# A change to a kernel

A Trainium2 kernel in raw Bass. Each change is traced through the code before it is run; then its result is given, and at the end why.

## The inputs

From the reference program:

~~~python
kernel_name = 'mk_hybrid_d1_jaxref_r8_a5a37f'
~~~

The reference program's inputs, by name, type and shape:

~~~text
L0_attn_a_x: float32 [4, 1024, 128]
L0_attn_a_cos: float32 [256, 128]
L0_attn_a_sin: float32 [256, 128]
L0_attn_a_Wq: float32 [128, 1024]
L0_attn_a_Wk: float32 [128, 3072]
L0_attn_a_Wv: float32 [128, 3072]
L0_attn_a_Wb: float32 [128, 24]
L0_attn_a_Wa: float32 [128, 8]
L0_attn_a_A_log: float32 [8]
L0_attn_a_dt_bias: float32 [8]
L0_attn_a_conv_q: float32 [1024, 4]
L0_attn_a_conv_k: float32 [3072, 4]
L0_attn_a_conv_v: float32 [3072, 4]
L0_attn_a_Wg: float32 [128, 1024]
L0_attn_a_rms_weight: float32 [128]
L0_attn_a_Wo: float32 [1024, 128]
L0_attn_b_ln_g: float32 [128]
L0_attn_b_ln_b: float32 [128]
L0_attn_b_Wx: float32 [128, 128]
L0_attn_b_Ww: float32 [128, 128]
L0_attn_b_bw: float32 [128]
L0_attn_b_Wk: float32 [128, 128]
L0_attn_b_Wv: float32 [128, 128]
L0_attn_b_Wr: float32 [128, 128]
L0_attn_b_Wo: float32 [128, 128]
L0_ffn_router_W: float32 [128, 15]
L0_ffn_router_b: float32 [15]
L0_ffn_sW1: float32 [128, 128]
L0_ffn_sb1: float32 [128]
L0_ffn_sW2: float32 [128, 128]
L0_ffn_sb2: float32 [128]
L0_ffn_eW1: float32 [15, 128, 128]
L0_ffn_eb1: float32 [15, 128]
L0_ffn_eW2: float32 [15, 128, 128]
L0_ffn_eb2: float32 [15, 128]
~~~

## The kernel

This version passes the check below. Parts that the changes do not touch are left out, as marked.

~~~python
import math
from contextlib import ExitStack
import numpy as np
import concourse.bass as bass
from concourse import mybir
F32 = mybir.dt.float32
BF16 = mybir.dt.bfloat16
ALU = mybir.AluOpType
ACT = mybir.ActivationFunctionType
AX = mybir.AxisListType
B, T, D = 4, 1024, 128
NTOK = B * T
NH, NHH, TAPS = 8, 3, 4
# ... lines 14 to 21 left out
TILE = 512
NT = NTOK // TILE
E_N, TOPK = 15, 3
# ... lines 25 to 58 left out
def need(eng, sem, n):
    if n >= 0:
        eng.wait_ge(sem, n + 1)
def prologue(nc, g, fetch):
    NC = T // TC
    QB = NTOK // 128 // B
    with ExitStack() as ctx:
        new_sem = semaphores(nc, ctx)
        sb = lambda n, s: ctx.enter_context(nc.sbuf_tensor("p_" + n, s, F32))
# ... lines 68 to 77 left out
        DEEP = 4
        gm = sb("gm", [128, DEEP, NC, TC])
        ex = g.ex
        pair = [ctx.enter_context(nc.psum_tensor(f"p_pair{i}", [128, 2, TILE], F32)) for i in range(2)]
# ... lines 82 to 89 left out
        raw_mm, x_ev, hat_mm, xn_ev, ga_mm = (sem(n) for n in ("raw_mm", "x_ready", "hat_mm", "xn_ready", "ga_mm"))
# ... lines 91 to 100 left out
        def _(sp):
            src = d["x"].rearrange("b t d -> (b t) d").rearrange("(j p) d -> p j d", p=128)
            sp.dma_start(g.ident[:, :], d["c_ident"]).then_inc(ld_id, 16)
# ... lines 104 to 134 left out
        def _(pe):
            def turn(dst, src, q, sem):
                for a in range(2):
                    for k in range(4):
                        last = nc.tensor.transpose(dst[:, a, 128 * k:128 * k + 128], src[:, QB * q + 4 * a + k, :], g.ident[:, :])
# ... lines 140 to 144 left out
            def hat(q):
                pe.wait_ge(hat_ev, q + 1)
                need(pe, xn_ev, 2 * q - 1)
                turn(HAT, xh, q, hat_mm)
            def gates(q):
                pe.wait_ge(xn_ev, 2 * q + 2)
# ... lines 151 to 161 left out
            gates(0)
            hat(2)
            gates(1)
            gates(2)
            hat(3)
            gates(3)
# ... lines 168 to 172 left out
            for h in range(NH):
                pe.wait_ge(gm_ev, h + 1)
                need(pe, ex_ev, h - 2)
                for a in range(2):
                    last = nc.tensor.matmul(GE[h % 2][:, a, :], after_bd[:, :], gm[:, h % DEEP, 16 * a:16 * (a + 1), :], start=True, stop=True)
                last.then_inc(ge_mm, 1)
        @block.scalar
        def _(act):
            def keep_x(q):
                for a in range(2):
                    act.wait_ge(raw_mm, 2 * q + a + 1)
                    nc.scalar.activation(g.xT[:, q, TILE * a:TILE * (a + 1)], RAW[:, a, :], ACT.Copy).then_inc(x_ev, 1)
            def square(q):
                act.wait_ge(cent_ev, q + 1)
                for j in range(QB * q, QB * (q + 1)):
                    last = nc.scalar.activation(sq[:, j, :], xh[:, j, :], ACT.Square, accum_out=var[:, j:j + 1])
                last.then_inc(sq_ev, 1)
            def keep_xn(q):
                for a in range(2):
                    act.wait_ge(hat_mm, 2 * q + a + 1)
                    nc.scalar.activation(g.xn[:, q, PAD + TILE * a:PAD + TILE * (a + 1)], HAT[:, a, :], ACT.Copy).then_inc(xn_ev, 1)
            for q in range(B):
                square(q)
                keep_x(q)
                if q >= 2:
                    keep_xn(q - 2)
            keep_xn(B - 2)
            keep_xn(B - 1)
            act.wait_ge(min_ev, 1)
            nc.scalar.activation(e[:, :, :], e[:, :, :], ACT.Exp).then_inc(e_ev, 1)
            act.wait_ge(w_in, 16 * 7)
            nc.scalar.activation(small[:, 2, :], small[:, 1, :], ACT.Exp).then_inc(al_ev, 1)
# ... lines 205 to 211 left out
            nc.scalar.activation(gx[:, :, :], GD[:, :, :], ACT.Exp).then_inc(gx_ev, 1)
            for h in range(NH):
                act.wait_ge(ge_mm, h + 1)
                nc.scalar.activation(ex[:, h, :], GE[h % 2][:, :, :].rearrange("p a x -> p (a x)"), ACT.Exp).then_inc(ex_ev, 1)
# ... lines 216 to 232 left out
        def _(dve):
# ... lines 234 to 265 left out
            bias = small[:, 0, :].unsqueeze(2).broadcast_to([128, NH, NC])
            nc.vector.tensor_tensor(z[:, :, :], GA[:, :, NHH * NH:32].rearrange("p c h -> p h c"), bias, ALU.add).then_inc(z_ev, 1)
# ... lines 268 to 291 left out
            def sums(h):
                if h == NH:
                    return
                need(dve, ge_mm, h - DEEP)
                nc.vector.tensor_tensor(gm[:, h % DEEP, :, :], gt[:, h, :].unsqueeze(2).broadcast_to([128, NC, TC]), upto, ALU.mult).then_inc(gm_ev, 1)
            dve.wait_ge(gt_ev, 1)
            for h in range(DEEP - 1):
                sums(h)
            for h in range(NH):
# ... lines 301 to 303 left out
                if h + DEEP - 1 < NH:
                    sums(h + DEEP - 1)
def delta_attention(nc, g):
# ... lines 307 to 313 left out
    with ExitStack() as ctx:
        new_sem = semaphores(nc, ctx)
        sb = lambda n, s, dt=F32: ctx.enter_context(nc.sbuf_tensor(n, s, dt))
# ... lines 317 to 354 left out
        S, Sg = two("S", [128, B, 128]), sb("Sg", [128, B, 128])
# ... lines 356 to 361 left out
        PP, TG = [pb(f"PP{i}", [128, TILE]) for i in range(2)], pb("TG", [128, U, 128])
        ZW, RA, RB, SD = pb("ZW", [128, U, 64]), pb("RA", [128, B, 128]), pb("RB", [128, B, 128]), pb("SD", [128, TILE])
# ... lines 364 to 901 left out
        def _(pe):
# ... lines 903 to 994 left out
            def ktr(N, hf):
# ... lines 996 to 1004 left out
                for u in units_of(hf):
                    last = nc.tensor.transpose(TG[:, u, :], kq[N % 2][:, u, :], g.ident[:, :])
# ... lines 1007 to 1011 left out
                    need(pe, ap_ev[hf], N - 1)
                else:
                    need(pe, kr_ev[hf], N)
                    need(pe, ksum_ev[hf], N)
                for u in units_of(hf):
                    last = mm(gram_bank(N, hf)[0:R, u % HU, :], kq[N % 2][:, u, 0:R], kq[N % 2][:, u, :], start=True, stop=True)
                last.then_inc(gram_mm[hf], 1)
            def vtr(N, hf):
                if not live(N):
                    return
                need(pe, vsilu_ev, N)
                need(pe, ap_ev[hf], last_of(N + BACK - 1))
                need(pe, vr_ev[hf], N - 1)
                for u in units_of(hf):
                    last = nc.tensor.transpose(TG[0:R, u, :], vt[:, u, :], g.ident[:, :])
                last.then_inc(vtr_mm[hf], 1)
            def zm(N):
                if not live(N):
                    return
                pe.wait_ge(ld_da[N % 2], 3 * uses(N))
                need(pe, yev_ev, N - 1)
                for u in range(U):
                    last = mm(ZW[0:64, u, :], apkB[N % 2][:, u, :], Dd[N % 2][:, u, :], start=True, stop=True)
                last.then_inc(zm_mm, 1)
            def wm(N):
                if not live(N):
                    return
                need(pe, zev_ev, N)
                pe.wait_ge(ld_y[N % 2], 3 * uses(N))
                for u in range(U):
                    last = mm(ZW[0:64, u, :], Zt[:, u, :], Yf[N % 2][:, u, BLK:R], start=True, stop=True)
                last.then_inc(wm_mm, 1)
            def m3(N):
                if not live(N):
                    return
                need(pe, w12_ev, N)
                for u in range(U):
                    last = mm(ZW[0:32, u, 32:64], Zt[:, u, 0:32], Yf[N % 2][:, u, 64:96], start=True, stop=True)
                last.then_inc(m3_mm, 1)
            def ot(N):
                if not live(N):
                    return
                need(pe, osb_ev, N)
                for cc in range(NCC):
                    last = nc.tensor.transpose(ot_ps[:, cc * 128:(cc + 1) * 128], osb[:, cc, :], g.ident[:, :])
                last.then_inc(ot_mm, 1)
            def out(N):
                if not live(N):
                    return
                need(pe, og_ev, N)
                mm(SD[:, 0:256], wo[N // KSTEPS % 2][:, :], og[:, :], start=True, stop=True).then_inc(out_mm, 1)
            for f in range(NF):
                r, c = f - BACK - 1, f - BACK
                v_tile(c, 0)
                v_tile(c, 1)
                ktr(f - 1, 1)
                ks(r, 0)
                ktr(f - 1, 0)
                zm(c)
                ot(r - 1)
                w_(r, 0)
                v_tile(c, 2)
                out(r - 1)
                gate_tile(c)
                sr(r, 0)
                k_tile(f, 1)
                o_(r, 0)
                k_tile(f, 0)
                wm(c)
                ks(r, 1)
                gram(f - 1, 0)
                k_tile(f, 2)
                w_(r, 1)
                gram(f - 1, 1)
                k_tile(f, 3)
                o_(r, 1)
                m3(c)
                vtr(c, 1)
                vtr(c, 0)
                sr(r, 1)
# ... lines 1092 to 1097 stand in the diff
        sb = lambda n, s: ctx.enter_context(nc.sbuf_tensor(tag + n, s, F32))
        pb = lambda n: ctx.enter_context(nc.psum_tensor(tag + n, [128, TILE], F32))
        sem = lambda n: new_sem(tag + n)
        per_e = lambda n: [sem(f"{n}{e}") for e in range(NE)]
        w1, w2 = sb("w1", [128, NE, 128]), sb("w2", [128, NE, 128])
        b1, b2 = sb("b1", [128, NE]), sb("b2", [NE, 128])
        rw, rb = sb("rw", [128, E_N]), sb("rb", [128, E_N])
        rows = sb("rows", [128, 2, 4, 128])
        sq = sb("sq", [128, 4, 128])
        nm, var, rs = (sb(n, [128, 2, 4]) for n in ("nm", "var", "rs"))
        mhalf = sb("mhalf", [128, 4])
        xo = sb("xo", [128, 2, 4, 128])
        lg = sb("lg", [128, 4, NE])
        mx, den = sb("mx", [128, 4]), sb("den", [128, 4])
        p20, m20 = sb("p20", [128, 4, 20]), sb("m20", [128, 4, 20])
        top = sb("top", [128, 4, 8])
        held = sb("held", [128, 2])
# ... lines 1115 to 1121 stand in the diff
        py = [pb(f"py{i}") for i in range(2)]
        pl, pt, pr = pb("pl"), pb("pt"), pb("pr")
        turn_bank = lambda n: (py[1] if n == 1 else pr)[:, :].rearrange("p (a d) -> p a d", a=4)
        rows_mm, sum_ev, mean_ev, cent_ev, sq_ev, ve_ev, rs_ev, hat_ev, hat_mm, xn_ev, mhalf_ev = (
            sem(n) for n in ("rows_mm", "row_sum", "row_mean", "centred", "squared", "var_eps", "root", "normed", "hat_mm", "xn_ready", "mhalf"))
        st_mm, st_ev, stored = sem("store_mm"), sem("store_rows"), [sem(f"stored{i}") for i in range(2)]
        h_mm, relu, hs_ev, y_mm = (per_e(n) for n in ("h_mm", "relu", "scaled_h", "y_mm"))
        lg_mm, bias_ev, mx_ev, sub_ev, exp_ev, den_ev, rden_ev, p_ev, top_ev, topf_ev, m_ev, cw_ev, ct_mm, ct_ev, acc_ev = (
            sem(n) for n in ("logit_mm", "biased", "max_ready", "sub_ready", "exp_ready", "den_ready", "rden_ready", "p_ready",
                             "top_ready", "top3_ready", "match_ready", "cw_ready", "ct_mm", "cwt_ready", "acc_ready"))
        zeroed, router_in, w1_in, w2_in, gates_out = (sem(n) for n in ("zeroed", "router_in", "w1_in", "w2_in", "gates_out"))
        gates_in = [[sem(f"gates_in{p}_{k}") for k in range(len(GROUPS))] for p in range(2)]
        block = ctx.enter_context(nc.Block())
        d = g.dram
        x_of = lambda i: g.xT[:, i // 2, TILE * (i % 2):TILE * (i % 2 + 1)]
        xn_of = lambda i: g.xn[:, i // 2, PAD + TILE * (i % 2):PAD + TILE * (i % 2 + 1)]
        @block.sync
        def _(sp):
            sp.dma_start(rw[:, :], d["router_W"], allow_slow_non_contiguous=True).then_inc(router_in, 16)
            sp.dma_start(rb[:, :], d["router_b"].partition_broadcast(128)).then_inc(router_in, 16)
            sp.dma_start(w1[:, 0:E_N, :], d["eW1"].rearrange("e d h -> d e h")).then_inc(w1_in, 16)
            sp.dma_start(w1[:, E_N, :], d["sW1"]).then_inc(w1_in, 16)
            sp.dma_start(b1[:, 0:E_N], d["eb1"].rearrange("e h -> h e"), allow_slow_non_contiguous=True).then_inc(w1_in, 16)
            sp.dma_start(b1[:, E_N:NE], d["sb1"].unsqueeze(1), allow_slow_non_contiguous=True).then_inc(w1_in, 16)
            sp.dma_start(w2[:, 0:E_N, :], d["eW2"].rearrange("e d h -> d e h")).then_inc(w2_in, 16)
            sp.dma_start(w2[:, E_N, :], d["sW2"]).then_inc(w2_in, 16)
            sp.dma_start(b2[0:E_N, :], d["eb2"]).then_inc(w2_in, 16)
            sp.dma_start(b2[E_N:NE, :], d["sb2"].unsqueeze(0)).then_inc(w2_in, 16)
            for n in range(NT):
                sp.wait_ge(ct_ev, n + 1)
                sp.dma_start(gates_d[n % 2], cwt[n % 2][0:E_N, :]).then_inc(gates_out, 16)
                sp.wait_ge(gates_out, 16 * (n + 1))
                need(sp, hs_ev[E_N - 1], n - 2)
                for k, (a, b) in enumerate(GROUPS):
                    sp.dma_start(gates[n % 2][:, a:b, :], gates_d[n % 2, a:b].partition_broadcast(128)).then_inc(gates_in[n % 2][k], 16)
        @block.tensor
        def _(pe):
            mm = nc.tensor.matmul
            def rows_of(n):
                if n >= NT:
# ... lines 1162 to 1167 stand in the diff
            def hat(n):
                if n >= NT:
                    return
                pe.wait_ge(hat_ev, n + 1)
                for a in range(4):
                    end = nc.tensor.transpose(turn_bank(n)[:, a, :], rows[:, n % 2, a, :], g.ident[:, :])
                end.then_inc(hat_mm, 1)
            def r_lg(n):
                if n == 0:
                    pe.wait_ge(router_in, 32)
                pe.wait_ge(xn_ev, n + 1)
                need(pe, bias_ev, n - 1)
                for a in range(4):
                    end = mm(pt[:, a * NE:a * NE + E_N], xn_of(n)[:, a * 128:(a + 1) * 128], rw[:, :], start=True, stop=True)
# ... lines 1182 to 1188 stand in the diff
                end.then_inc(st_mm, 1)
            def r_ct(n):
                pe.wait_ge(cw_ev, n + 1)
                need(pe, ct_ev, n - 1)
                for a in range(4):
                    end = nc.tensor.transpose(pl[0:NE, a * 128:(a + 1) * 128], cw[:, a, :], g.ident[:, :])
# ... lines 1195 to 1201 stand in the diff
                if e >= WIDE:
                    pe.wait_ge(relu[e - WIDE], n + 1)
                else:
                    need(pe, relu[NE + e - WIDE], n - 1)
                mm(ph[(n * NE + e) % WIDE][:, :], w1[:, e, :], xn_of(n), start=True, stop=True).then_inc(h_mm[e], 1)
            rows_of(0)
            rows_of(1)
            hat(0)
# ... lines 1210 to 1225 stand in the diff
                        rows_of(n + 2)
                    if e == 11:
                        hat(n + 2)
                    if n + 1 < NT:
                        if e == 0:
                            r_lg(n + 1)
                        if e == 7:
                            r_ct(n + 1)
                    if last and n and e == 14:
                        store_turn(n - 1)
            if last:
                store_turn(NT - 1)
        @block.scalar
        def _(act):
            def square(n):
                if n >= NT:
                    return
                act.wait_ge(cent_ev, n + 1)
                need(act, sq_ev, n - 1)
                for a in range(4):
                    end = nc.scalar.activation(sq[:, a, :], rows[:, n % 2, a, :], ACT.Square, accum_out=var[:, n % 2, a:a + 1])
                end.then_inc(sq_ev, 1)
            def keep_xn(n):
                if n >= NT:
                    return
                act.wait_ge(hat_mm, n + 1)
                nc.scalar.activation(xn_of(n).rearrange("p (a d) -> p a d", a=4), turn_bank(n), ACT.Copy).then_inc(xn_ev, 1)
            def keep_out(n):
                act.wait_ge(st_mm, n + 1)
                if n >= 2:
                    act.wait_ge(stored[n % 2], 16 * (n // 2))
                nc.scalar.activation(xo[:, n % 2, :, :], turn_bank(0), ACT.Copy).then_inc(st_ev, 1)
                act.wait_ge(st_ev, n + 1)
                dst = d["out"].rearrange("b t d -> (b t) d")[TILE * n:TILE * (n + 1), :].rearrange("(a p) d -> p a d", p=128)
                nc.scalar.dma_start(dst, xo[:, n % 2, :, :]).then_inc(stored[n % 2], 16)
# ... lines 1261 to 1266 stand in the diff
            keep_xn(1)
            r_exp(0)
            act.wait_ge(w1_in, 64)
# ... lines 1270 to 1290 stand in the diff
        @block.gpsimd
        def _(pool):
            nc.gpsimd.memset(mhalf[:, :], -0.5).then_inc(mhalf_ev, 1)
            pool.wait_ge(mhalf_ev, 1)
            for n in range(NT):
                pool.wait_ge(ve_ev, n + 1)
                need(pool, hat_ev, n - 2)
                nc.gpsimd.tensor_tensor(rs[:, n % 2, :], var[:, n % 2, :], mhalf[:, :], ALU.pow).then_inc(rs_ev, 1)
        @block.vector
        def _(dve):
            spread = lambda t, n: t[:, n % 2, :].unsqueeze(2).broadcast_to([128, 4, 128])
            def centre(n):
                if n >= NT:
                    return
                dve.wait_ge(rows_mm, n + 1)
                need(dve, mean_ev, n - 2)
                nc.vector.tensor_reduce(nm[:, n % 2, :], turn_bank(n), AX.X, ALU.add).then_inc(sum_ev, 1)
                dve.wait_ge(sum_ev, n + 1)
                nc.vector.tensor_scalar(nm[:, n % 2, :], nm[:, n % 2, :], -1.0 / D, None, ALU.mult).then_inc(mean_ev, 1)
                dve.wait_ge(mean_ev, n + 1)
                need(dve, hat_mm, n - 2)
                nc.vector.tensor_tensor(rows[:, n % 2, :, :], turn_bank(n), spread(nm, n), ALU.add).then_inc(cent_ev, 1)
            def var_eps(n):
                if n >= NT:
                    return
                dve.wait_ge(sq_ev, n + 1)
                nc.vector.tensor_scalar(var[:, n % 2, :], var[:, n % 2, :], 1.0 / D, 1e-5, ALU.mult, ALU.add).then_inc(ve_ev, 1)
            def norm(n):
                if n >= NT:
                    return
                dve.wait_ge(rs_ev, n + 1)
                nc.vector.tensor_tensor(rows[:, n % 2, :, :], rows[:, n % 2, :, :], spread(rs, n), ALU.mult).then_inc(hat_ev, 1)
            def r_sub(n):
                dve.wait_ge(lg_mm, n + 1)
                if n == 0:
                    dve.wait_ge(router_in, 32)
                need(dve, p_ev, n - 1)
                v = lg[:, :, 0:E_N]
                nc.vector.tensor_tensor(v, pt[:, 0:4 * NE].rearrange("p (a e) -> p a e", e=NE)[:, :, 0:E_N], rb[:, :].unsqueeze(1).broadcast_to([128, 4, E_N]), ALU.add).then_inc(bias_ev, 1)
                dve.wait_ge(bias_ev, n + 1)
                nc.vector.tensor_reduce(mx[:, :], v, AX.X, ALU.max).then_inc(mx_ev, 1)
                dve.wait_ge(mx_ev, n + 1)
                nc.vector.tensor_tensor(v, v, mx[:, :].unsqueeze(2).broadcast_to([128, 4, E_N]), ALU.subtract).then_inc(sub_ev, 1)
            def r_top(n):
                dve.wait_ge(exp_ev, n + 1)
                nc.vector.tensor_reduce(den[:, :], lg[:, :, 0:E_N], AX.X, ALU.add).then_inc(den_ev, 1)
                dve.wait_ge(den_ev, n + 1)
                nc.vector.reciprocal(den[:, :], den[:, :]).then_inc(rden_ev, 1)
                dve.wait_ge(rden_ev, n + 1)
                nc.vector.tensor_tensor(p20[:, :, 0:E_N], lg[:, :, 0:E_N], den[:, :].unsqueeze(2).broadcast_to([128, 4, E_N]), ALU.mult).then_inc(p_ev, 1)
                dve.wait_ge(p_ev, n + 1)
                nc.vector.memset(held[:, 0:1], 0.0)
                for a in range(4):
                    end = nc.vector.max(top[:, a, :], p20[:, a, :])
                end.then_inc(top_ev, 1)
                dve.wait_ge(top_ev, n + 1)
                nc.vector.memset(top[:, :, TOPK:8], -1.0).then_inc(topf_ev, 1)
                dve.wait_ge(topf_ev, n + 1)
                nc.vector.memset(held[:, 1:2], 0.0)
                for a in range(4):
                    end = nc.vector.match_replace(m20[:, a, :], top[:, a, :], p20[:, a, :], -2.0)
                end.then_inc(m_ev, 1)
                dve.wait_ge(m_ev, n + 1)
                need(dve, ct_mm, n - 1)
                nc.vector.scalar_tensor_tensor(cw[:, :, 0:E_N], m20[:, :, 0:E_N], -1.5, p20[:, :, 0:E_N], ALU.is_lt, ALU.mult).then_inc(cw_ev, 1)
            def r_cwt(n):
                dve.wait_ge(ct_mm, n + 1)
                need(dve, y_mm[0], n - 2)
                if n >= 2:
                    dve.wait_ge(gates_out, 16 * (n - 1))
                nc.vector.tensor_copy(cwt[n % 2][:, :], pl[0:NE, :]).then_inc(ct_ev, 1)
            nc.vector.memset(p20[:, :, :], -1.0)
            nc.vector.memset(cw[:, :, :], 1.0).then_inc(zeroed, 1)
            dve.wait_ge(zeroed, 1)
            centre(0)
            centre(1)
            var_eps(0)
            norm(0)
            var_eps(1)
            norm(1)
            r_sub(0)
            r_top(0)
            def add(n):
                dve.wait_ge(y_mm[NE - 1], n + 1)
                nc.vector.tensor_tensor(x_of(n), py[n % 2][:, :], x_of(n), ALU.add).then_inc(acc_ev, 1)
            r_cwt(0)
            for n in range(NT):
                for e in range(NE):
                    if n and e == 2:
                        add(n - 1)
                    dve.wait_ge(relu[e], n + 1)
                    if e >= DEEP:
                        dve.wait_ge(y_mm[e - DEEP], n + 1)
                    else:
                        need(dve, y_mm[NE + e - DEEP], n - 1)
# ... lines 1386 to 1394 stand in the diff
                        var_eps(n + 2)
                    if e == 10:
                        norm(n + 2)
                    if n + 1 < NT:
                        if e == 2:
                            r_sub(n + 1)
                        if e == 5:
                            r_top(n + 1)
                        if e == 8:
                            r_cwt(n + 1)
            add(NT - 1)
def decay_attention(nc, g):
    NG = NTOK // 128
    NGB = NG // B
    LV = 7
    MASKED, W = 7, 64
    with ExitStack() as ctx:
        new_sem = semaphores(nc, ctx)
        sb = lambda n, s: ctx.enter_context(nc.sbuf_tensor("b_" + n, s, F32))
        sem = lambda n: new_sem("b_" + n)
        w = sb("w", [128, 6, 128])
        bw, neg_bw = sb("bw", [128, 1]), sb("neg_bw", [128, 1])
        gain = sb("gain", [128, 2])
        masks = sb("masks", [128, MASKED, W])
        bmask = sb("bmask", [128, 128])
        F, rF, kB = (sb(n, [128, NTOK]) for n in ("F", "rF", "kB"))
        V = sb("V", [128, NG, 128])
        Pc = sb("Pc", [128, NG, 2, W])
        loaded, gain_in = sem("loaded"), sem("gain_in")
        d = g.dram
        loads = [(w[:, i, :], d["b_" + n]) for i, n in enumerate(("Wx", "Ww", "Wk", "Wv", "Wr", "Wo"))] + [
            (bw[:, :], d["b_bw"].unsqueeze(1)), (masks[:, :, :].rearrange("p a b -> p (a b)"), d["c_bmasks"]), (bmask[:, :], d["c_bdiag"])]
        def fetch(sp):
            sp.dma_start(gain[:, 0:1], d["b_ln_g"].unsqueeze(1)).then_inc(gain_in, 16)
            sp.dma_start(gain[:, 1:2], d["b_ln_b"].unsqueeze(1)).then_inc(gain_in, 16)
            for dst, src in loads:
                sp.dma_start(dst, src).then_inc(loaded, 16)
        rows, sq = sb("rows", [128, 2, 4, 128]), sb("sq", [128, 4, 128])
        nm, var, rs = (sb(n, [128, 2, 4]) for n in ("nm", "var", "rs"))
        mhalf = sb("mhalf", [128, 4])
        P = sb("P", [128, NG, 2, 128])
        kBr = sb("kBr", [128, NG, 128])
        z1 = sb("z1", [128, 2, TILE])
        S = sb("S", [128, 2, B, 128])
        uS = sb("uS", [128, 2, B, 128])
        oT = sb("oT", [128, 2, B, 128])
        pair = [ctx.enter_context(nc.psum_tensor(f"b_pair{i}", [128, 2, TILE], F32)) for i in range(4)]
        bank = [pair[i // 2][:, i % 2, :] for i in range(8)]
        mm = nc.tensor.matmul
        zx, zx_ev, z_mm, f_ev, k_mm, k_ev, r_mm, r_ev, v_mm, v_ev, nb_ev = (
            sem(n) for n in ("zx", "zx_ready", "z_mm", "f_ready", "k_mm", "k_ready", "r_mm", "r_ready", "v_mm", "v_ready", "neg_bias"))
        p_mm, p_ev, far_ev, up_ev, t_ev, cleared, spread_ev = (
            sem(n) for n in ("p_mm", "p_ready", "far_ready", "up_ready", "rk_updated", "p_cleared", "p_spread"))
        kt_mm, kt_ev, u_mm, u_ev, s_ev, a_mm, o_ev, y_mm, y_ev, z_ev = (
            sem(n) for n in ("kt_mm", "kt_ready", "u_mm", "u_ready", "s_ready", "a_mm", "o_ready", "y_mm", "y_ready", "s_zero"))
        NEAR = MASKED * B
        FAR = [(l, b) for l in range(MASKED, LV + 1) for b in range(B)]
        NP = NEAR + len(FAR)
        pair_of = lambda n: 3 if n < 2 * B else n % 4
        before = {n: max((m for m in range(n) if pair_of(m) == pair_of(n)), default=None) for n in range(NP)}
        far_no = {key: NEAR + i for i, key in enumerate(FAR)}
        rows_mm, sum_ev, mean_ev, cent_ev, sq_ev, ve_ev, rs_ev, hat_ev, hat_mm, xn_ev, mhalf_ev = (
            sem(n) for n in ("rows_mm", "row_sum", "row_mean", "centred", "squared", "var_eps", "root", "normed", "hat_mm", "xn_ready", "mhalf"))
        turned, hatted = (bank[i].rearrange("p (a d) -> p a d", a=4) for i in (4, 5))
        x_of = lambda i: g.xT[:, i // 2, TILE * (i % 2):TILE * (i % 2 + 1)]
        xn_of = lambda i: g.xn[:, i // 2, PAD + TILE * (i % 2):PAD + TILE * (i % 2 + 1)]
        block = ctx.enter_context(nc.Block())
        @block.sync
        def _(sp):
            fetch(sp)
        def steps():
            for i in range(NT):
                yield "tile", i
                for l in range(2):
                    b, odd = divmod(i - 2 - l, 2)
                    if not odd and 0 <= b < B - 1:
                        yield "near", (l, b)
            yield "near", (0, B - 1)
            yield "near", (1, B - 1)
            for l in range(2, LV + 1):
# ... lines 1475 to 1483 left out
        def _(pe):
            def rows_of(i):
                if i >= NT:
                    return
                need(pe, cent_ev, i - 1)
                for a in range(4):
                    last = nc.tensor.transpose(turned[:, a, :], x_of(i)[:, a * 128:(a + 1) * 128], g.ident[:, :])
                last.then_inc(rows_mm, 1)
            def hat(i):
                if i >= NT:
                    return
                pe.wait_ge(hat_ev, i + 1)
                need(pe, xn_ev, i - 1)
                for a in range(4):
                    last = nc.tensor.transpose(hatted[:, a, :], rows[:, i % 2, a, :], g.ident[:, :])
                last.then_inc(hat_mm, 1)
            def tile(i):
                x = xn_of(i)
                rows_of(i + 2)
                pe.wait_ge(xn_ev, i + 1)
# ... lines 1504 to 1516 left out
            def pair_free(n):
                m = before[n]
                if m is None:
                    if pair_of(n) < 3:
                        for ev in (k_ev, r_ev, f_ev, v_ev, xn_ev, cent_ev):
                            pe.wait_ge(ev, NT)
# ... lines 1523 to 1569 left out
            for q in range(NG // 4):
                need(pe, kt_ev, q - 2)
                for a in range(4):
                    i = 4 * q + a
                    last = nc.tensor.transpose(bank[q % 2][:, a * 128:(a + 1) * 128], kB[:, i * 128:(i + 1) * 128], g.ident[:, :])
# ... lines 1575 to 1606 left out
        def _(act):
            def square(i):
                if i >= NT:
                    return
                act.wait_ge(cent_ev, i + 1)
                need(act, sq_ev, i - 1)
                for a in range(4):
                    last = nc.scalar.activation(sq[:, a, :], rows[:, i % 2, a, :], ACT.Square, accum_out=var[:, i % 2, a:a + 1])
                last.then_inc(sq_ev, 1)
            def keep_xn(i):
                if i >= NT:
                    return
                act.wait_ge(hat_mm, i + 1)
                nc.scalar.activation(xn_of(i), bank[5], ACT.Identity, scale=gain[:, 0:1], bias=gain[:, 1:2]).then_inc(xn_ev, 1)
            def tile(i):
# ... lines 1622 to 1625 left out
                nc.scalar.activation(rF[:, TILE * i:TILE * (i + 1)], bank[2], ACT.Sigmoid).then_inc(r_ev, 1)
                keep_xn(i + 1)
                act.wait_ge(z_mm, i + 1)
                nc.scalar.activation(F[:, TILE * i:TILE * (i + 1)], bank[0], ACT.Sigmoid, scale=-1.0, bias=neg_bw[:, :]).then_inc(f_ev, 1)
                square(i + 2)
# ... lines 1631 to 1645 left out
            square(0)
            square(1)
            act.wait_ge(gain_in, 32)
            keep_xn(0)
            act.wait_ge(nb_ev, 1)
            for i in range(NT):
                tile(i)
            act.wait_ge(cleared, NT)
# ... lines 1654 to 1665 left out
        def _(pool):
            nc.gpsimd.memset(mhalf[:, :], -0.5).then_inc(mhalf_ev, 1)
            pool.wait_ge(mhalf_ev, 1)
            for i in range(NT):
# ... lines 1670 to 1674 left out
        def _(dve):
            EPS = 1e-5
            spread = lambda t, i: t[:, i % 2, :].unsqueeze(2).broadcast_to([128, 4, 128])
            def centre(i):
                if i >= NT:
# ... lines 1680 to 1687 left out
            def var_eps(i):
                if i >= NT:
# ... lines 1690 to 1692 left out
            def norm(i):
                if i >= NT:
# ... lines 1695 to 1697 left out
            def tile(i):
# ... lines 1699 to 1702 left out
                nc.vector.tensor_copy(kB[:, TILE * i:TILE * (i + 1)], bank[1]).then_inc(k_ev, 1)
# ... lines 1704 to 1716 left out
            def merge(l, b):
# ... lines 1718 to 1723 left out
                hs = 1 << (l - 1)
                v = lambda t: t[:, s0:s1].rearrange("p (n two h) -> p n two h", two=2, h=hs)
                fv, rv, kv = v(F), v(rF), v(kB)
                sh = [128, T // (2 * hs), hs]
                mid, end = fv[:, :, 0, hs - 1:hs].broadcast_to(sh), fv[:, :, 1, hs - 1:hs].broadcast_to(sh)
# ... lines 1729 to 1773 left out
def build(nc, dram, phases="abcd"):
    with ExitStack() as ctx:
        sb = lambda n, s, dt=F32: ctx.enter_context(nc.sbuf_tensor(n, s, dt))
# ... lines 1777 to 1780 left out
        g.ident = sb("ident", [128, 128])
# ... lines 1782 to 1810 left out
~~~

## The check

Each version is built for the chip and then run in the instruction-level simulator with its race detector on. The run must end, and the outputs must be finite and agree with the reference within bounds. A version can fail by a data race, a semaphore race, a deadlock, NaN or inf, wrong values, a read of memory that it has not written, or a refusal by the build. The simulator fills memory that was never written with NaN and refuses most reads of bytes that still belong to an earlier tile. The race detector takes semaphore waits and drains, with what follows from them, as order. Queue order serves between TensorE's matmuls and transposes, except in the row-tile case below; on another engine it does not order a compute instruction's write after an earlier compute instruction's read, whatever the distance. It also counts as data races, when nothing orders them, two engines on one PSUM bank and 32-partition quadrant, reads included; two matmuls from different row tiles of one tiling mode into one bank and quadrant; and two Pool instructions in which different Q7 cores both read or both write the same 16 partitions, the cores being counted from each operand's start partition. A wait on an engine's compute instruction covers its earlier compute instructions. Most reads of SBUF or PSUM bytes last written under another tensor's name are refused, padding included.

## Change 1, to the kernel above

~~~diff
--- before.py
+++ after.py
@@ -1092,6 +1092,7 @@
 def normed_mixture(nc, g, tag, last=False):
     NE = E_N + 1
     DEEP = 4
+    LEAD = E_N + 1
     GROUPS = [(0, 4), (4, 8), (8, 12), (12, E_N)]
     with ExitStack() as ctx:
         new_sem = semaphores(nc, ctx)
@@ -1115,7 +1116,8 @@
         cw = sb("cw", [128, 4, NE])
         cwt = [sb(f"cwt{i}", [NE, TILE]) for i in range(2)]
         gates = [sb(f"gates{i}", [128, E_N, TILE]) for i in range(2)]
-        hr, hs = sb("hr", [128, DEEP, TILE]), sb("hs", [128, DEEP, TILE])
+        hr, hs = sb("hr", [128, NE, TILE]), sb("hs", [128, DEEP, TILE])
+        warm = sb("warm", [128, 1])
         gates_d = nc.dram_tensor(tag + "gates_d", (2, E_N, TILE), F32, kind="Internal").ap()
         WIDE = 3
         ph = [pb(f"ph{i}") for i in range(WIDE)]
@@ -1162,6 +1164,8 @@
                     return
                 if n > 1:
                     pe.wait_ge(xn_ev, n)
+                if last:
+                    need(pe, st_ev, n - 4)
                 for a in range(4):
                     end = nc.tensor.transpose(turn_bank(n)[:, a, :], x_of(n)[:, a * 128:(a + 1) * 128], g.ident[:, :])
                 end.then_inc(rows_mm, 1)
@@ -1182,7 +1186,7 @@
                 end.then_inc(lg_mm, 1)
             def store_turn(n):
                 pe.wait_ge(acc_ev, n + 1)
-                pe.wait_ge(xn_ev, min(n + 3, NT))
+                pe.wait_ge(xn_ev, min(n + 4, NT))
                 need(pe, st_ev, n - 1)
                 for a in range(4):
                     end = nc.tensor.transpose(turn_bank(0)[:, a, :], x_of(n)[:, a * 128:(a + 1) * 128], g.ident[:, :])
@@ -1195,7 +1199,7 @@
                 end.then_inc(ct_mm, 1)
             def hidden(n, e):
                 n, e = n + e // NE, e % NE
-                if n == NT:
+                if n >= NT:
                     return
                 if e == 0:
                     pe.wait_ge(xn_ev, n + 1)
@@ -1210,16 +1214,18 @@
             r_lg(0)
             hat(1)
             pe.wait_ge(w1_in, 64)
-            hidden(0, 0)
-            hidden(0, 1)
+            for e in range(WIDE):
+                hidden(0, e)
             r_ct(0)
+            for e in range(WIDE, LEAD):
+                hidden(0, e)
             pe.wait_ge(w2_in, 64)
             for n in range(NT):
                 pe.wait_ge(ct_ev, n + 1)
                 need(pe, acc_ev, n - 2)
                 mm(py[n % 2][:, :], b2[:, :], cwt[n % 2][:, :], start=True, stop=False)
                 for e in range(NE):
-                    hidden(n, e + 2)
+                    hidden(n, e + LEAD)
                     pe.wait_ge(hs_ev[e], n + 1)
                     mm(py[n % 2][:, :], w2[:, e, :], hs[:, e % DEEP, :], start=False, stop=e == NE - 1).then_inc(y_mm[e], 1)
                     if e == 1:
@@ -1261,6 +1267,7 @@
             def r_exp(n):
                 act.wait_ge(sub_ev, n + 1)
                 nc.scalar.activation(lg[:, :, 0:E_N], lg[:, :, 0:E_N], ACT.Exp).then_inc(exp_ev, 1)
+            nc.scalar.activation(warm[:, :], g.ident[:, 0:1], ACT.Exp)
             square(0)
             square(1)
             keep_xn(0)
@@ -1270,21 +1277,19 @@
             for n in range(NT):
                 for e in range(NE):
                     act.wait_ge(h_mm[e], n + 1)
-                    if e >= DEEP:
-                        act.wait_ge(hs_ev[e - DEEP], n + 1)
-                    else:
-                        need(act, hs_ev[NE + e - DEEP], n - 1)
-                    nc.scalar.activation(hr[:, e % DEEP, :], ph[(n * NE + e) % WIDE][:, :], ACT.Relu, bias=b1[:, e:e + 1]).then_inc(relu[e], 1)
-                    if n + 1 < NT:
-                        if e == 3:
-                            r_exp(n + 1)
-                    if e == 6:
-                        square(n + 2)
-                    if e == 13:
-                        keep_xn(n + 2)
-                    if last and n and e == 15:
-                        keep_out(n - 1)
+                    need(act, hs_ev[e], n - 1)
+                    nc.scalar.activation(hr[:, e, :], ph[(n * NE + e) % WIDE][:, :], ACT.Relu, bias=b1[:, e:e + 1]).then_inc(relu[e], 1)
+                    if n:
+                        if e == 2:
+                            r_exp(n)
+                        if e == 5:
+                            square(n + 1)
+                        if e == 11:
+                            keep_xn(n + 1)
+                    if last and n > 1 and e == 15:
+                        keep_out(n - 2)
             if last:
+                keep_out(NT - 2)
                 keep_out(NT - 1)
                 for i in range(2):
                     act.wait_ge(stored[i], 16 * (NT // 2))
@@ -1386,9 +1391,9 @@
                     if e < E_N:
                         if e % 4 == 0:
                             dve.wait_ge(gates_in[n % 2][e // 4], 16 * (n // 2 + 1))
-                        nc.vector.tensor_tensor(hs[:, e % DEEP, :], gates[n % 2][:, e, :], hr[:, e % DEEP, :], ALU.mult).then_inc(hs_ev[e], 1)
+                        nc.vector.tensor_tensor(hs[:, e % DEEP, :], gates[n % 2][:, e, :], hr[:, e, :], ALU.mult).then_inc(hs_ev[e], 1)
                     else:
-                        nc.vector.tensor_copy(hs[:, e % DEEP, :], hr[:, e % DEEP, :]).then_inc(hs_ev[e], 1)
+                        nc.vector.tensor_copy(hs[:, e % DEEP, :], hr[:, e, :]).then_inc(hs_ev[e], 1)
                     if e == 4:
                         centre(n + 2)
                     if e == 7:
~~~

### Trace

1. Hunks in order.
- `LEAD = E_N + 1` is 16.
- `hr` grows to [128, 16, 512]; `warm` [128, 1] is new; `hs` keeps 4 slots.
- `rows_of` gains `need(pe, st_ev, n - 4)` when `last` (bank `pr`).
- `store_turn` waits `xn_ev` at `min(n + 4, NT)`.
- `hidden` returns for `n >= NT`.
- The PE prologue issues hidden(0,0..2), `r_ct(0)`, hidden(0,3..15); the loop issues hidden(n, e + 16).
- ACT gains an Exp into `warm`.
- The ACT loop waits `hs_ev[e]`, writes `hr[:, e, :]`, and does `r_exp(n)`, `square(n+1)`, `keep_xn(n+1)` for n ≥ 1 at e = 2, 5, 11; `keep_out(n-2)` is at e = 15, with two after the loop.
- DVE reads `hr[:, e, :]`.

2. Space. `hr` goes from 8 to 32 KiB per partition. The printed tiles here: w1+w2 16, gates 60, hr 32, hs 8, cwt 4, rows 4, xo 4, sq 2, small ones about 3, so about 133 KiB. `decay_attention`, under the same `g`, holds F, rF, kB 48, V 16, Pc 16, P 32, kBr 16, S, uS, oT 12, rows, sq, z1 10, masks and weights about 5: about 155 KiB. The phase stays below one that already fits.

3. `warm`. Output is SBUF fp32 on ACT, input `g.ident[:, 0:1]`, written by the load in the first phase; `rows_of(0)` reads the same tile with no wait in this block, so for that read the order must come from before this block, and likely for ACT's too. Values are exp(0) or exp(1). Nobody reads `warm`, and later ACT increments cover it.

4. `hr` reuse. relu(n,e) writes slot e. Does it overwrite a value that DVE still reads? `need(act, hs_ev[e], n - 1)` waits for n: at n=0 nothing, at n=1 hs_ev[e] ≥ 1, at n=7 ≥ 7, which is the completed read of the previous tile. DVE waits `relu[e]` ≥ n+1 before reading, and `hs[:, e % DEEP]` keeps its `y_mm` waits. Both directions are ordered, and each semaphore has one incrementing engine.

5. `ph` reuse. hidden(0,0..2) use slots 0..2 with waits at -1 skipped. hidden(0,3) waits `relu[0]` ≥ 1, hidden(0,15) `relu[12]` ≥ 1. hidden(1,0) has slot 16 % 3 = 1, last used by e=13, and waits `relu[13]` ≥ 1. The slot's previous use is always three back, so each matmul follows the ACT read. hidden(1,0) also waits `xn_ev` ≥ 2, met by the prologue's `keep_xn(1)`. At n=7 every hidden(8, e) returns.

6. Prologue deadlock? `r_ct(0)` on PE waits `cw_ev` ≥ 1, which needs DVE `r_top(0)`, which needs `r_exp(0)`, issued on ACT before any relu. `r_exp(0)` needs `lg_mm` from `r_lg(0)`, before hidden. No cycle. hidden(0,3..15) then needs only relu(0,0..12), which has no `hs_ev` wait at n=0 and no other ACT work between.

7. First trip, n=0, PE against ACT's tile 1 work.
- PE e=0: hidden(1,0), y, `r_lg(1)`. e=1: `rows_of(2)` with `xn_ev` ≥ 2.
- DVE e=2: `r_sub(1)` needs `lg_mm` 2, given. e=4: `centre(2)` needs `rows_mm` 3, given. e=5: `r_top(1)` needs `exp_ev` 2, from ACT after relu(1,2). That relu needs hidden(1,2), issued at PE e=2, and `hs_ev[2]` ≥ 1, already done. Closed.
- DVE e=7: `var_eps(2)` needs square(2), after relu(1,5), which needs hidden(1,5) and `hs_ev[5]`; PE e=5 waits only relu(1,2) first. Closed.
- PE e=7: `r_ct(1)` needs `cw_ev` 2 from DVE e=5. DVE e=8 `r_cwt(1)` follows.
- DVE e=10: `norm(2)`. PE e=11: `hat(2)`. ACT `keep_xn(2)` after relu(1,11) needs `hat_mm` 3: PE needs hidden(1,11) behind relu(1,8), then `hs_ev[11]`, then hat. None waits on `keep_xn(2)`. hidden(1,15) waits relu(1,12), after `keep_xn(2)`, which is already fed.
The one-tile shift of ACT has no cycle.

8. Bank `pr` in the last mixture. The writers are rows_of, hat and store_turn; the readers are centre, keep_xn and keep_out. Could `store_turn(0)`, PE n=1 e=14, overwrite hat(3) from e=11 before ACT reads it? It waits `xn_ev` ≥ 4, which is `keep_xn(3)` complete. That is ACT n=2 e=11: relu(2,11) needs hidden(2,11), issued at PE n=1 e=11, and `hs_ev[11]` ≥ 2. PE at e=14 has passed both, and no `keep_out` sits before it on ACT. Reachable and ordered.

9. Next `rows_of(4)`, PE n=2 e=1, overwrites store_turn(0)'s result. It waits st_ev ≥ 1, so `keep_out(0)`, at ACT n=2 e=15. Is this a cycle? relu(2,15) needs hidden(2,15), issued at PE n=1 e=15, and `hs_ev[15]` ≥ 2, from DVE n=1 e=15, whose `y_mm[11]` ≥ 2 is PE n=1. `keep_out(0)` needs `st_mm` 1, from PE n=1 e=14. All precede PE n=2 e=1. DVE can supply hs(2,0) and hs(2,1) meanwhile, since relu(2,0) is earlier on ACT, and its `centre(4)` comes at e=4. No cycle. Generally, PE n e=1 waits keep_out(n-2) on ACT at (n,15), which hidden(n,15) from iteration n-1 feeds.

10. Middle and tail. n=5: store_turn(4) waits `xn_ev` ≥ 8, keep_xn(7) on ACT n=6 e=11; hat(7) was at PE n=5 e=11. n=7: store_turn(6) waits st_ev ≥ 6, keep_out(5) at ACT n=7 e=15, with `st_mm` 6 from PE n=6. After the loops: `keep_out(6)` needs `st_mm` 7; store_turn(7) waits acc_ev 8 and st_ev ≥ 7; keep_out(7) follows. All eight stores occur, four per `stored[i]`, matching the final 16·4.

11. Bank `py[1]` also serves `turn_bank(1)`. The bias matmul at n=1 comes after PE passed `xn_ev` ≥ 2 in hidden(1,0), so `keep_xn(1)` has read it. The Trainium skill's PSUM page makes two engines on one bank and quadrant a collision; every PE-against-ACT or DVE pair on `pr`, `pt` (`bias_ev`), `pl` (`ct_ev`) and `py` (`acc_ev`) still has a wait.

12. Small buffers under later ACT work. `lg`: r_exp(n) follows `sub_ev`, and the next r_sub waits `p_ev`. `var[n%2]`: square(n) waits `cent_ev` n+1, behind DVE norm(n-2), which waited for Pool's read through `rs_ev`. `rows`: centre(n) waits `hat_mm` n-1; norm writes after `rs_ev`, which lies behind `sq_ev`. `xo` still waits `stored`.

13. Weighing. Data, counts and shapes agree on first, middle and last trips. The riskiest new access is rows_of(n) overwriting `pr` while keep_out(n-4) lags one tile behind; `need(pe, st_ev, n - 4)` closes it, and step 9 finds no cycle there. Left-out lines in `build` leave only the space total unseen, bounded by step 2. The forecast is a pass.

Verdict before the run: it passes the check (chance of passing: 91 in 100).

### Result

The version passed the check. It also gave the right result on a Trainium2 chip.

## Why change 1 passed

A near version failed with a data race:

~~~text
PsumBankConflict: PSUM bank conflict (core 0): Activation READ(f2pr) and the earlier PE WRITE(f2pr) both use PSUM bank 7, partitions 0-31, and nothing orders them: the earlier instruction is PE instruction #14666 and engine Activation is only synchronized with PE instructions through #14659.
Prior Instruction I-62171 :  PE Matmult out=[dt.float32@f2pr_set+384:[[512, 128], [1, 128]]] in=[dt.float32@ident_set:[[128, 128], [1, 128]], dt.float32@xT_set+384:[[4096, 128], [1, 128]]] start_tensor_calc=True stop_tensor_calc=True is_transpose=True tile_size=(128, 128) tile_position=(0, 0)  update:S[f2store_mm]++1
[cut]
~~~

From that version to this one:

~~~diff
--- before.py
+++ after.py
@@ -1165,4 +1165,6 @@
                 if n > 1:
                     pe.wait_ge(xn_ev, n)
+                if last:
+                    need(pe, st_ev, n - 4)
                 for a in range(4):
                     end = nc.tensor.transpose(turn_bank(n)[:, a, :], x_of(n)[:, a * 128:(a + 1) * 128], g.ident[:, :])
@@ -1185,5 +1187,5 @@
             def store_turn(n):
                 pe.wait_ge(acc_ev, n + 1)
-                pe.wait_ge(xn_ev, min(n + 3, NT))
+                pe.wait_ge(xn_ev, min(n + 4, NT))
                 need(pe, st_ev, n - 1)
                 for a in range(4):
@@ -1283,5 +1285,5 @@
                         if e == 5:
                             square(n + 1)
-                        if e == 13:
+                        if e == 11:
                             keep_xn(n + 1)
                     if last and n > 1 and e == 15:
~~~

The tight place is bank `pr`, shared by `rows_of`, `hat` and `store_turn`. PE issues `hat(n + 2)` at e = 11 of tile n and `store_turn(n - 1)` at e = 14. ACT now reads that hat only in its own next tile, n + 1, as `keep_xn(n + 2)`. `pe.wait_ge(xn_ev, min(n + 4, NT))`, called with n - 1, asks for n + 3 increments, so `keep_xn(n + 2)` has finished.

The near version asked for `min(n + 3, NT)`, one increment fewer, which covers only `keep_xn(n + 1)`. Its message names the PE write that updates `f2store_mm`, and an ACT read of `f2pr` ordered only through #14659. ACT reads `pr` only in `keep_xn` and `keep_out`, and `keep_out` waits for `st_mm`, so the reader is `keep_xn`, at e = 13 there. If ids count only matmuls and transposes, #14659 fits the hidden matmul of e = 13. Moving `keep_xn` to e = 11 shifts the read but does not order it. The added wait in `rows_of` guards another overwrite, that of `store_turn`'s result before `keep_out` reads it, which this message does not name.

The starting kernel also had `min(n + 3, NT)`. There `keep_xn(n + 2)` preceded relu(n, 14) on ACT, and PE's `hs_ev[14]` wait came before `store_turn`.

The deciding rule is the check's and the PSUM page's: two engines must not use one bank and quadrant unordered.

The trace in hindsight. Step 8 decided it: it asked whether `store_turn(0)` could overwrite hat(3) and closed that with `xn_ev` ≥ 4, the wait the near version lacked. Step 10 confirms the last trips. Step 13 ranks the `rows_of` overwrite as riskiest; the near message concerns the `store_turn` overwrite, which step 8 had already closed. Step 3's load of `g.ident` and step 2's total rested partly on left-out lines; the pass settles the build and the checker's order, and the chip run gave the right result.

To carry over. When a reader is moved a tile later on its engine, recount every wait that guards its PSUM bank against the next writer, including order that came only indirectly through another semaphore such as `hs_ev`.
